# A change to a kernel

A Trainium2 kernel in Tile for eight cores. Each change is traced through the code before it is run; then its result is given, and at the end why.

## The inputs

From the reference program:

~~~python
kernel_name = 'mk_adj_ffn_d1_adj_r2_56a2d4'
~~~

The reference program's inputs, by name, type and shape, before any split over the cores:

~~~text
x: bfloat16 [8, 1024, 128]
adj: bfloat16 [8, 1024, 1024]
nodemask: bfloat16 [8, 1024]
L0_gnn_weight: bfloat16 [5, 128, 128]
L0_gnn_w_ih: bfloat16 [384, 128]
L0_gnn_w_hh: bfloat16 [384, 128]
L0_gnn_b_ih: bfloat16 [384]
L0_gnn_b_hh: bfloat16 [384]
L0_ffn_Wr: bfloat16 [128, 8]
L0_ffn_br: bfloat16 [8]
L0_ffn_W1: bfloat16 [8, 128, 256]
L0_ffn_b1: bfloat16 [8, 256]
L0_ffn_W2: bfloat16 [8, 256, 128]
L0_ffn_b2: bfloat16 [8, 128]
L0_ffn_gamma: bfloat16 [128]
L0_ffn_beta: bfloat16 [128]
~~~

## The kernel

This version passes the check below.

~~~python
import math
from concourse import bass, mybir
from concourse.kernels.custom_comms.operand import get_peer_info
from concourse.libnrt import PhysicalAddress, logical_to_physical_core_id
from concourse.masks import make_identity
ACT = mybir.ActivationFunctionType
ALU = mybir.AluOpType
AX = mybir.AxisListType
ENG = mybir.EngineType
BF = mybir.dt.bfloat16
F32 = mybir.dt.float32
U32 = mybir.dt.uint32
P = 128
N = 1024
NB = 8
NC = 4
CW = 256
E = 8
L = 5
CORES = [list(range(8))]
LN_EPS = 1e-5
EXP_LN_SET = "natural_log_exp_and_others"
def input_shard_spec():
    shard = ("core_a", "core_b", "hbm")
    return {
        "x": (shard, None, None),
        "adj": (shard, None, None),
        "nodemask": (shard, None),
    }
def chip_core(arm, rank):
    logical = arm.logical - arm.logical % 8 + rank
    return PhysicalAddress.from_phys(logical_to_physical_core_id(logical, arm.node_id_4), node_id=arm.node_id_4)
def send(nc, cc, arm, c, every, mine, out_v):
    rank = arm.logical % 8
    if rank:
        to = get_peer_info(arm.pa, chip_core(arm, 0))
        cc.remote_dma(
            every[:, rank, :], mine, remote_sem=cc.sems[c],
            pid=to.peer_pid, routing_id=to.peer_routing_id, dma_engine_mask=to.peer_dma_mask,
        )
        return
    cc.wait_entry_barrier(synchronizes=[every[:]])
    nc.sync.dma_start(out_v[c][:, 0], mine)
    inc = sum(bin(get_peer_info(chip_core(arm, r), arm.pa).peer_dma_mask).count("1") for r in range(1, 8))
    cc.wait_inc(cc.sems[c], inc, acquire=[every[:]])
    nc.sync.dma_start(out_v[c][:, 1:], every[:, 1:])
def kernel(tc, ins, outs):
    nc = tc.nc
    out = outs[0]
    mm = nc.tensor.matmul
    V = nc.vector
    S = nc.scalar
    G = nc.gpsimd
    with (
        tc.sbuf_pool(name="const", bufs=1) as const,
        tc.sbuf_pool(name="work", bufs=2) as work,
        tc.psum_pool(name="psum", bufs=1) as psum,
    ):
        def ps(tag, shape, dt=F32):
            return psum.tile(shape, dt, name="ps" + tag, tag=tag, bufs=2)
        S.preload_act_table(ACT.Sigmoid)
        load = nc.sync.dma_start
        xs = [const.tile([P, 2, 2, P], BF, name=f"xs{u}") for u in range(2)]
        for u in range(2):
            load(xs[u][:], ins["x"][0].rearrange("(c p b) d -> p c b d", c=NC, b=2)[:, 2 * u : 2 * u + 2])
        pieces = [(0, 2), (2, 4), (4, 6), (6, 7), (7, 8)]
        adj = [const.tile([P, hi - lo, N], BF, name=f"adj{lo}") for lo, hi in pieces]
        amat = [const.tile([P, hi - lo, N], BF, name=f"amat{lo}") for lo, hi in pieces]
        block = {b: amat[i][:, b - lo, :] for i, (lo, hi) in enumerate(pieces) for b in range(lo, hi)}
        adj_src = ins["adj"][0].rearrange("(b p) j -> p b j", p=P)
        def load_adj(i):
            lo, hi = pieces[i]
            load(adj[i][:], adj_src[:, lo:hi, :])
        wg = [const.tile([P, P], BF, name=f"wg{l}") for l in range(L)]
        wih = const.tile([P, 3, P], BF, name="wih")
        whh = const.tile([P, 3, P], BF, name="whh")
        bias_rows = const.tile([6, P], BF, name="bias_rows")
        load(wg[0][:], ins["L0_gnn_weight"][0])
        load_adj(0)
        load(whh[:], ins["L0_gnn_w_hh"].rearrange("(p g) d -> p g d", g=3))
        load(wih[:], ins["L0_gnn_w_ih"].rearrange("(p g) d -> p g d", g=3))
        load_adj(1)
        load(bias_rows[0:3, :], ins["L0_gnn_b_ih"].rearrange("(g c) -> g c", c=P))
        load(bias_rows[3:6, :], ins["L0_gnn_b_hh"].rearrange("(g c) -> g c", c=P))
        for i in range(2, 5):
            load_adj(i)
        for l in range(1, L):
            load(wg[l][:], ins["L0_gnn_weight"][l])
        rows = const.tile([1, 2 * P + E], BF, name="rows")
        load(rows[:, 0:P], ins["L0_ffn_gamma"][:].unsqueeze(0))
        load(rows[:, P : 2 * P], ins["L0_ffn_beta"][:].unsqueeze(0))
        load(rows[:, 2 * P :], ins["L0_ffn_br"][:].unsqueeze(0))
        wr = const.tile([P, E], BF, name="wr")
        load(wr[:], ins["L0_ffn_Wr"][:, :])
        b1r = const.tile([E, 2, P], BF, name="b1r")
        load(b1r[:], ins["L0_ffn_b1"].rearrange("e (g f) -> e g f", f=P))
        b2r = const.tile([E, P], BF, name="b2r")
        load(b2r[:], ins["L0_ffn_b2"][:, :])
        maskT = const.tile([P, N], BF, name="maskT")
        load(maskT[:], ins["nodemask"][:, :].broadcast_to([P, N]))
        w1 = const.tile([P, E, 2 * P], BF, name="w1")
        load(w1[:], ins["L0_ffn_W1"].rearrange("e d f -> d e f"))
        w2 = const.tile([P, E, 2, P], BF, name="w2")
        load(w2[:], ins["L0_ffn_W2"].rearrange("e (g f) d -> f e g d", f=P))
        warm_src = const.tile([P, 512], BF, name="warm_src")
        V.memset(warm_src[:], 0.0)
        ident = const.tile([P, P], BF, name="ident")
        make_identity(nc, ident[:])
        cr = const.tile([P, P + E], BF, name="cr")
        V.tensor_scalar(cr[:, 0:P], ident[:], -1.0 / P, None, op0=ALU.add)
        eps = const.tile([P, 1], F32, name="eps")
        V.memset(eps[:], LN_EPS)
        ones_row = const.tile([1, P], BF, name="ones_row")
        V.memset(ones_row[:], 1.0)
        ones_f = const.tile([P, P], F32, name="ones_f")
        G.memset(ones_f[:], 1.0)
        neghalf = const.tile([P, 4], F32, name="neghalf")
        G.memset(neghalf[:], -0.5)
        iota = const.tile([E, 1], F32, name="iota")
        G.iota(iota[:], pattern=[[0, 1]], base=0, channel_multiplier=1, allow_small_or_imprecise_dtypes=True)
        xT = [const.tile([P, CW], BF, name=f"xT{c}") for c in range(NC)]
        hT = [work.tile([P, CW], BF, name=f"hT{c}") for c in range(NC)]
        wihT = const.tile([P, 3, P], BF, name="wihT")
        whhT = const.tile([P, 3, P], BF, name="whhT")
        bias = const.tile([P, 6], F32, name="bias")
        brz = const.tile([P, 2], F32, name="brz")
        b1T = const.tile([P, 2, E], F32, name="b1T")
        gb = const.tile([P, 2 * P], BF, name="gb")
        def warm(n):
            pw = ps("M", [P, 512])
            for i in range(n):
                mm(pw[:], lhsT=warm_src[:, 0:P], rhs=warm_src[:], start=True, stop=True)
        late = []
        def late_weights():
            pc = ps("M", [P, 2 * E + E + 2 * P])
            for g in range(2):
                mm(pc[:, g * E : (g + 1) * E], lhsT=b1r[:, g, :], rhs=ident[0:E, 0:E], start=True, stop=True)
            mm(pc[:, 2 * E : 3 * E], lhsT=cr[:, 0:P], rhs=wr[:], start=True, stop=True)
            mm(pc[:, 3 * E :], lhsT=ones_row[:], rhs=rows[:, 0 : 2 * P], start=True, stop=True)
            late.append(pc)
        def late_weights_out():
            (pc,) = late
            S.copy(gb[:], pc[:, 3 * E :])
            V.tensor_copy(b1T[:].rearrange("p g e -> p (g e)"), pc[:, 0 : 2 * E])
            V.tensor_scalar(cr[:, P:], pc[:, 2 * E : 3 * E], 1.0 / N, None, op0=ALU.mult)
        x1T = [const.tile([P, CW], BF, name=f"x1T{c}") for c in range(NC)]
        hm = [const.tile([P, CW], BF, name=f"hm{c}") for c in range(NC)]
        mcols = [maskT[:, c * CW : (c + 1) * CW] for c in range(NC)]
        def message(l, c, h):
            pm = ps("M", [P, 2, P])
            for k in range(2):
                mm(pm[:, k, :], lhsT=h[c][:, k * P : (k + 1) * P], rhs=wg[l][:], start=True, stop=True)
            ms = work.tile([P, 2, P], BF, name=f"ms{c}")
            return ms, pm
        def message_out(on_dve, ms, pm):
            if on_dve:
                V.tensor_copy(ms[:], pm[:])
            else:
                S.copy(ms[:], pm[:])
        def aggregate(pa, j, c, ms, ks=(0, 1)):
            for k in ks:
                mm(
                    pa[j][:], lhsT=ms[:, k, :], rhs=block[2 * c + k][:, j * 512 : (j + 1) * 512],
                    start=(c == 0 and k == 0), stop=(c == NC - 1 and k == 1),
                )
        def gate_rz(c, h):
            prz = ps("RZ", [P, 2, CW])
            mm(prz[:, 0, :], lhsT=whhT[:, 0, :], rhs=h[c][:], start=True, stop=False, skip_group_check=True)
            mm(prz[:, 1, :], lhsT=whhT[:, 1, :], rhs=h[c][:], start=False, stop=False, skip_group_check=True)
            return prz
        def gate_n(c, h):
            pih = ps("IH", [P, 2, CW])
            mm(pih[:, 1, :], lhsT=whhT[:, 2, :], rhs=h[c][:], start=True, stop=True, skip_group_check=True)
            return pih
        def gate_i(prz, pih, ag):
            mm(prz[:, 0, :], lhsT=wihT[:, 0, :], rhs=ag[:], start=False, stop=False, skip_group_check=True)
            mm(prz[:, 1, :], lhsT=wihT[:, 1, :], rhs=ag[:], start=False, stop=True, skip_group_check=True)
            mm(pih[:, 0, :], lhsT=wihT[:, 2, :], rhs=ag[:], start=False, stop=True, skip_group_check=True)
        def agg_out(pa, c):
            a = work.tile([P, CW], BF, name=f"ag{c}")
            S.copy(a[:], pa[c // 2][:, (c % 2) * CW : (c % 2 + 1) * CW])
            return a
        def sig(c, prz):
            r = work.tile([P, CW], BF, name=f"r{c}")
            z = work.tile([P, CW], BF, name=f"z{c}")
            S.activation(r[:], prz[:, 0, :], ACT.Sigmoid, bias=brz[:, 0:1])
            S.activation(z[:], prz[:, 1, :], ACT.Sigmoid, bias=brz[:, 1:2])
            return r, z
        def keep(l, c, z, h):
            zh = work.tile([P, CW], BF, name=f"zh{c}")
            G.tensor_tensor(zh[:], z[:], (hm if l == L - 1 else h)[c][:], op=ALU.mult)
            if l == L - 1:
                zx = work.tile([P, CW], BF, name=f"zx{c}")
                G.tensor_tensor(zx[:], zh[:], xT[c][:], op=ALU.add)
                return zx
            return zh
        def dve_t(c, pih, r):
            t = work.tile([P, CW], BF, name=f"t{c}")
            V.scalar_tensor_tensor(t[:], pih[:, 1, :], bias[:, 5:6], r[:], op0=ALU.add, op1=ALU.mult)
            return t
        def dve_t2(c, pih, t):
            t2 = work.tile([P, CW], BF, name=f"t2{c}")
            V.tensor_tensor(t2[:], pih[:, 0, :], t[:], op=ALU.add)
            return t2
        def comp(l, c, z):
            zc = work.tile([P, CW], BF, name=f"zc{c}")
            V.tensor_scalar(zc[:], z[:], -1.0, 1.0, op0=ALU.mult, op1=ALU.add)
            if l == L - 1:
                zcm = work.tile([P, CW], BF, name=f"zcm{c}")
                V.tensor_tensor(zcm[:], zc[:], mcols[c], op=ALU.mult)
                return zcm
            return zc
        def tanh(c, t2):
            nn = work.tile([P, CW], BF, name=f"nn{c}")
            S.activation(nn[:], t2[:], ACT.Tanh, bias=bias[:, 2:3])
            return nn
        def dve2(c, zc, nn):
            v = work.tile([P, CW], BF, name=f"v{c}")
            V.tensor_tensor(v[:], zc[:], nn[:], op=ALU.mult)
            return v
        def dve3(l, c, v, zh):
            dst = x1T[c] if l == L - 1 else work.tile([P, CW], BF, name=f"hT{c}")
            V.tensor_tensor(dst[:], v[:], zh[:], op=ALU.add)
            return dst
        w2c = const.tile([P, E, 2, 2 * P], BF, name="w2c")
        b2c = const.tile([E, 2 * P], BF, name="b2c")
        def times_gamma(lo, hi):
            n = hi - lo
            V.tensor_tensor(
                w2c[:, lo:hi, :, P:].rearrange("f e g d -> f (e g) d"),
                w2c[:, lo:hi, :, 0:P].rearrange("f e g d -> f (e g) d"),
                gb[:, 0:P].unsqueeze(1).broadcast_to([P, 2 * n, P]), op=ALU.mult,
            )
        def experts_centre(l):
            lo = 2 * l
            src = w2[:, lo : lo + 2].rearrange("f e g d -> f (e g) d")
            nm = work.tile([P, 4], F32, name="nm")
            V.tensor_reduce(nm[:], src, axis=AX.X, op=ALU.add)
            V.tensor_scalar(nm[:], nm[:], 1.0 / P, None, op0=ALU.mult)
            V.tensor_tensor(
                w2c[:, lo : lo + 2, :, 0:P].rearrange("f e g d -> f (e g) d"), src,
                nm[:].unsqueeze(2).broadcast_to([P, 4, P]), op=ALU.subtract,
            )
            if l:
                times_gamma(lo - 2, lo)
            if l == 3:
                times_gamma(lo, lo + 2)
            if l == 2:
                nb = work.tile([E, 1], F32, name="nb")
                V.tensor_reduce(nb[:], b2r[:], axis=AX.X, op=ALU.add)
                V.tensor_scalar(nb[:], nb[:], -1.0 / P, None, op0=ALU.mult)
                V.tensor_scalar(b2c[:, 0:P], b2r[:], nb[:], None, op0=ALU.add)
                V.tensor_tensor(b2c[:, P:], b2c[:, 0:P], gb[0:E, 0:P], op=ALU.mult)
        xcn = [const.tile([P, 2, 2 * P], BF, name=f"xcn{c}") for c in range(NC)]
        lgt = const.tile([P, NC, 2, E], F32, name="lgt")
        mvx = const.tile([P, NC, 2, 2], F32, name="mvx")
        rstd = const.tile([P, NC, 2], F32, name="rstd")
        x1v = [t[:].rearrange("d (p b) -> d b p", b=2) for t in x1T]
        pxn = [None] * NC
        def ln2_center(c):
            pxn[c] = ps("M" if c < 2 else "A", [P, 2, P + E])
            for b in range(2):
                mm(pxn[c][:, b, :], lhsT=x1v[c][:, b, :], rhs=cr[:], start=True, stop=True)
        def ln2_square(c, blocks, on_dve):
            for b in blocks:
                if on_dve:
                    st = work.tile([P, 6], F32, name="stx")
                    V.bn_stats(st[:], pxn[c][:, b, 0:P])
                    V.bn_aggr(mvx[:, c, b, :], st[:])
                else:
                    junk = work.tile([P, P], BF, name="junk")
                    S.activation(
                        junk[:], pxn[c][:, b, 0:P], ACT.Square, scale=P**-0.5, accum_out=mvx[:, c, b, 1:2]
                    )
        def ln2_logit(c):
            V.tensor_copy(lgt[:, c], pxn[c][:, :, P:])
        def ln2_out(c):
            S.copy(xcn[c][:, :, 0:P], pxn[c][:, :, 0:P])
        ordered = tc.manual_schedule(engines={ENG.PE, ENG.Activation, ENG.DVE, ENG.Pool})
        ordered.__enter__()
        def convert(i):
            V.tensor_scalar(amat[i][:], adj[i][:], 0.0, None, op0=ALU.not_equal)
        def token_slots(t):
            return t.rearrange("d (p b) -> d b p", b=2)
        def transposed(src):
            px = ps("IH", [P, 2, CW])
            for i in range(2):
                for b in range(2):
                    mm(token_slots(px[:, i, :])[:, b, :], lhsT=src[:, i, b, :], rhs=ident[:], start=True, stop=True)
            return px
        def gate_weights(src):
            pt = ps("RZ", [P, 3 * P])
            for g in range(3):
                mm(
                    pt[:].rearrange("d (p g) -> d g p", g=3)[:, g, :], lhsT=src[:, g, :], rhs=ident[:],
                    start=True, stop=True,
                )
            return pt
        stx = [const.tile([P, 2, 2, 6], F32, name=f"st0{u}") for u in range(2)]
        mv0 = [const.tile([P, 2, 2, 2], F32, name=f"mv0{u}") for u in range(2)]
        rs0 = [const.tile([P, 2, 2], F32, name=f"rs0{u}") for u in range(2)]
        xn0 = [const.tile([P, 2, 2, P], BF, name=f"xn0{u}") for u in range(2)]
        blocks = [(i, b) for i in range(2) for b in range(2)]
        nm0 = [const.tile([P, 2, 2], F32, name=f"nm0{u}") for u in range(2)]
        def x_stats(u):
            for i, b in blocks:
                V.bn_stats(stx[u][:, i, b, :], xs[u][:, i, b, :])
        def x_aggr(u):
            for i, b in blocks:
                V.bn_aggr(mv0[u][:, i, b, :], stx[u][:, i, b, :])
            ve = work.tile([P, 2, 2], F32, name="ve0")
            V.tensor_scalar(ve[:], mv0[u][:, :, :, 1], LN_EPS, None, op0=ALU.add)
            G.tensor_tensor(rs0[u][:], ve[:], neghalf[:].rearrange("p (i b) -> p i b", i=2), op=ALU.pow)
        def x_shift(u):
            V.scalar_tensor_tensor(
                nm0[u][:], mv0[u][:, :, :, 0], -1.0, rs0[u][:], op0=ALU.mult, op1=ALU.mult
            )
        def x_normal(u):
            for i, b in blocks:
                S.activation(
                    xn0[u][:, i, b, :], xs[u][:, i, b, :], ACT.Identity,
                    bias=nm0[u][:, i, b : b + 1], scale=rs0[u][:, i, b : b + 1],
                )
        def h_start(u, px):
            for i in range(2):
                V.tensor_copy(hT[2 * u + i][:], px[:, i, :])
        warm(8)
        ms = [None] * NC
        pa = [ps("A", [P, 512]) for j in range(2)]
        x_stats(0)
        x_aggr(0)
        x_stats(1)
        x_shift(0)
        x_normal(0)
        px0 = transposed(xn0[0])
        warm(2)
        x_aggr(1)
        convert(0)
        x_shift(1)
        h_start(0, px0)
        x_normal(1)
        for c in range(2):
            ms[c], pm = message(0, c, hT)
            message_out(False, ms[c], pm)
        h_start(1, transposed(xn0[1]))
        pt = gate_weights(whh)
        S.copy(whhT[:].rearrange("d g c -> d (g c)"), pt[:])
        aggregate(pa, 0, 0, ms[0])
        for c in range(2, NC):
            ms[c], pm = message(0, c, hT)
            message_out(False, ms[c], pm)
        pt = gate_weights(wih)
        S.copy(wihT[:].rearrange("d g c -> d (g c)"), pt[:])
        aggregate(pa, 1, 0, ms[0])
        convert(1)
        for u in range(2):
            px = transposed(xs[u])
            for i in range(2):
                S.copy(xT[2 * u + i][:], px[:, i, :])
        pb = ps("M", [P, 6])
        mm(pb[:], lhsT=bias_rows[:], rhs=ident[0:6, 0:6], start=True, stop=True)
        V.tensor_copy(bias[:], pb[:])
        V.tensor_tensor(brz[:], bias[:, 0:2], bias[:, 3:5], op=ALU.add)
        aggregate(pa, 0, 1, ms[1])
        aggregate(pa, 1, 1, ms[1])
        rz = [None] * NC
        ih = [None] * NC
        for c in range(2):
            rz[c] = gate_rz(c, hT)
            ih[c] = gate_n(c, hT)
        convert(2)
        aggregate(pa, 0, 2, ms[2])
        aggregate(pa, 1, 2, ms[2])
        convert(3)
        aggregate(pa, 0, 3, ms[3], ks=(0,))
        aggregate(pa, 1, 3, ms[3], ks=(0,))
        convert(4)
        aggregate(pa, 0, 3, ms[3], ks=(1,))
        for l in range(L):
            last = l == L - 1
            ag = [agg_out(pa, 0), agg_out(pa, 1), None, None]
            new = [None] * NC
            if l:
                rz[0] = gate_rz(0, hT)
                ih[0] = gate_n(0, hT)
                gate_i(rz[0], ih[0], ag[0])
                gate_i(rz[1], ih[1], ag[1])
                aggregate(pa, 1, 2, ms[2], ks=(1,))
                aggregate(pa, 1, 3, ms[3])
            else:
                aggregate(pa, 1, 3, ms[3], ks=(1,))
                gate_i(rz[0], ih[0], ag[0])
                gate_i(rz[1], ih[1], ag[1])
            r0, z0 = sig(0, rz[0])
            t0 = dve_t(0, ih[0], r0)
            t20 = dve_t2(0, ih[0], t0)
            r1, z1 = sig(1, rz[1])
            t1 = dve_t(1, ih[1], r1)
            zh0 = keep(l, 0, z0, hT)
            zh1 = keep(l, 1, z1, hT)
            zc0 = comp(l, 0, z0)
            nn0 = tanh(0, t20)
            t21 = dve_t2(1, ih[1], t1)
            ag[2] = agg_out(pa, 2)
            ag[3] = agg_out(pa, 3)
            nn1 = tanh(1, t21)
            rz[2] = gate_rz(2, hT)
            rz[3] = gate_rz(3, hT)
            ih[2] = gate_n(2, hT)
            gate_i(rz[2], ih[2], ag[2])
            v0 = dve2(0, zc0, nn0)
            zc1 = comp(l, 1, z1)
            new[0] = dve3(l, 0, v0, zh0)
            nms = [None] * NC
            if not last:
                nms[0], pm0 = message(l + 1, 0, new)
            ih[3] = gate_n(3, hT)
            gate_i(rz[3], ih[3], ag[3])
            v1 = dve2(1, zc1, nn1)
            new[1] = dve3(l, 1, v1, zh1)
            if not last:
                message_out(True, nms[0], pm0)
            r2, z2 = sig(2, rz[2])
            r3, z3 = sig(3, rz[3])
            zh2 = keep(l, 2, z2, hT)
            zh3 = keep(l, 3, z3, hT)
            if l == L - 2:
                for c in range(2):
                    G.tensor_tensor(hm[c][:], new[c][:], mcols[c], op=ALU.mult)
            if not last:
                nrz = [None] * NC
                nih = [None] * NC
                npa = [ps("A", [P, 512]) for j in range(2)]
                aggregate(npa, 0, 0, nms[0])
                nms[1], pm1 = message(l + 1, 1, new)
                message_out(False, nms[1], pm1)
                aggregate(npa, 1, 0, nms[0])
                aggregate(npa, 0, 1, nms[1])
                aggregate(npa, 1, 1, nms[1])
            else:
                ln2_center(0)
                ln2_center(1)
                ln2_square(0, (0, 1), False)
            t2 = dve_t(2, ih[2], r2)
            t22 = dve_t2(2, ih[2], t2)
            t3 = dve_t(3, ih[3], r3)
            zc2 = comp(l, 2, z2)
            nn2 = tanh(2, t22)
            t23 = dve_t2(3, ih[3], t3)
            zc3 = comp(l, 3, z3)
            if last:
                ln2_square(1, (0, 1), False)
            nn3 = tanh(3, t23)
            v2 = dve2(2, zc2, nn2)
            new[2] = dve3(l, 2, v2, zh2)
            v3 = dve2(3, zc3, nn3)
            new[3] = dve3(l, 3, v3, zh3)
            if l == L - 2:
                for c in range(2, NC):
                    G.tensor_tensor(hm[c][:], new[c][:], mcols[c], op=ALU.mult)
            if not last:
                nms[2], pm2 = message(l + 1, 2, new)
                message_out(False, nms[2], pm2)
                nrz[1] = gate_rz(1, new)
                nih[1] = gate_n(1, new)
                nms[3], pm3 = message(l + 1, 3, new)
                message_out(False, nms[3], pm3)
                if l == 0:
                    late_weights()
                    late_weights_out()
                aggregate(npa, 0, 2, nms[2])
                aggregate(npa, 0, 3, nms[3])
                aggregate(npa, 1, 2, nms[2], ks=(0,))
                hT, ms, pa, rz, ih = new, nms, npa, nrz, nih
                experts_centre(l)
        S.preload_act_table_set(EXP_LN_SET)
        ln2_center(2)
        ln2_center(3)
        x1b = [const.tile([P, 4, P], BF, name=f"x1b{q}") for q in range(2)]
        px1 = []
        for q in range(2):
            px = ps("IH", [P, 4, P], BF)
            for i in range(2):
                for b in range(2):
                    nc.tensor.transpose(px[:, 2 * i + b, :], x1v[2 * q + i][:, b, :], ident[:])
            px1.append(px)
        def x1_natural(q):
            V.tensor_tensor(x1b[q][:], px1[q][:], gb[:, P:].unsqueeze(1).broadcast_to([P, 4, P]), op=ALU.add)
        ln2_square(2, (0, 1), False)
        ln2_square(3, (0,), True)
        ln2_square(3, (1,), False)
        lnv = work.tile([P, NC * 2], F32, name="lnv")
        S.activation(lnv[:], mvx[:, :, :, 1].rearrange("p c b -> p (c b)"), ACT.Ln, bias=eps[:])
        S.activation(rstd[:].rearrange("p c b -> p (c b)"), lnv[:], ACT.Exp, scale=-0.5)
        for c in range(NC):
            ln2_logit(c)
        x1_natural(0)
        prod = work.tile([P, NC * 2, E], F32, name="prod")
        V.tensor_tensor(
            prod[:], lgt[:].rearrange("p c b e -> p (c b) e"),
            rstd[:].rearrange("p c b -> p (c b)").unsqueeze(2).broadcast_to([P, NC * 2, E]), op=ALU.mult,
        )
        part = work.tile([P, E], F32, name="part")
        V.tensor_reduce(part[:], prod[:].rearrange("p s e -> p e s"), axis=AX.X, op=ALU.add)
        pl = ps("RZ", [P, E])
        mm(pl[:], lhsT=ones_row[:], rhs=rows[:, 2 * P :], start=True, stop=False)
        mm(pl[:], lhsT=ones_f[:], rhs=part[:], start=False, stop=True)
        dg = [const.tile([P, 2, P], BF, name=f"dg{c}") for c in range(NC)]
        xn2T = [const.tile([P, 2, CW], BF, name=f"xn2T{q}") for q in range(2)]
        def diagonal(c):
            eng = G if c == 3 else V
            for b in range(2):
                eng.tensor_scalar(dg[c][:, b, :], ident[:], rstd[:, c, b : b + 1], None, op0=ALU.mult)
        def normal(q):
            pn = ps("RZ", [P, 2, CW])
            for i in range(2):
                for b in range(2):
                    c = 2 * q + i
                    mm(
                        pn[:, i, b * P : (b + 1) * P], lhsT=xcn[c][:, b, 0:P], rhs=dg[c][:, b, :],
                        start=True, stop=True,
                    )
            S.copy(xn2T[q][:], pn[:])
        def xcn_gamma(c):
            V.tensor_tensor(
                xcn[c][:, :, P:], xcn[c][:, :, 0:P], gb[:, 0:P].unsqueeze(1).broadcast_to([P, 2, P]), op=ALU.mult
            )
        for c in range(NC):
            ln2_out(c)
        diagonal(3)
        x1_natural(1)
        diagonal(0)
        nmx = work.tile([P, 1], F32, name="nmx")
        V.tensor_reduce(nmx[:], pl[:], axis=AX.X, op=ALU.max, negate=True)
        ex = work.tile([P, E], F32, name="ex")
        sm = work.tile([P, 1], F32, name="sm")
        S.activation(ex[:], pl[:], ACT.Exp, bias=nmx[:], accum_out=sm[:])
        S.preload_act_table(ACT.Gelu)
        ri = work.tile([P, 1], F32, name="ri")
        V.reciprocal(ri[:], sm[:])
        rw = work.tile([P, E], F32, name="rw")
        V.tensor_scalar(rw[:], ex[:], ri[:], None, op0=ALU.mult)
        rwall = work.tile([P, 8, E], F32, name="rwall")
        with tc.collective(replica_groups=CORES, shared_outs=[rwall[:]], sems=1) as cc:
            inc = cc.remote_dma_broadcast_einops(rwall[:], rw[:], remote_sem=cc.sems[0], repeat="R p f -> S p R f")
            cc.wait_inc(cc.sems[0], inc, acquire=[rwall[:]])
        cap = float(math.ceil(8 * N * 1.25 / E)) / N
        rwc = work.tile([P, E], F32, name="rwc")
        diagonal(1)
        V.tensor_scalar(rwc[:], rw[:], cap, None, op0=ALU.mult)
        diagonal(2)
        xcn_gamma(0)
        warm(2)
        normal(0)
        normal(1)
        warm(2)
        every = [const.tile([P, 8, CW], BF, name=f"every{c}") for c in range(NC)]
        sends = tc.collective(replica_groups=CORES, shared_outs=[t[:] for t in every], sems=NC)
        cs = sends.__enter__()
        tot = work.tile([P, E], F32, name="tot")
        V.tensor_reduce(tot[:], rwall[:].rearrange("p r e -> p e r"), axis=AX.X, op=ALU.add)
        sc = work.tile([P, E], F32, name="sc")
        V.reciprocal(sc[:], tot[:])
        ss = work.tile([P, E], F32, name="ss")
        V.scalar_tensor_tensor(ss[:], sc[:], 1.0 / cap, rwc[:], op0=ALU.min, op1=ALU.mult)
        top = work.tile([P, 8], F32, name="top")
        V.max(top[:], ss[:])
        idx = work.tile([P, 8], U32, name="idx")
        V.max_index(idx[:], top[:], ss[:])
        sh = work.tile([P, E], F32, name="sh")
        V.tensor_scalar(sh[:], top[:], top[:, 0:1], None, op0=ALU.subtract)
        th = work.tile([P, E], F32, name="th")
        S.activation(th[:], sh[:], ACT.Tanh, scale=0.5)
        def expert(engine, k):
            return nc.values_load(
                idx[0:1, k : k + 1], engines=[engine], min_val=0, max_val=E - 1,
                skip_runtime_bounds_check_because="max_index of a row of 8 values is within 0..7",
            )
        e_pe = [expert(ENG.PE, 0), None]
        e_ac = [expert(ENG.Activation, k) for k in range(2)]
        e_dv = [expert(ENG.DVE, k) for k in range(2)]
        idf = work.tile([E, 2], F32, name="idf")
        V.tensor_copy(idf[:], idx[0:E, 0:2])
        hot = work.tile([E, 2], F32, name="hot")
        V.tensor_tensor(hot[:], idf[:], iota[:].broadcast_to([E, 2]), op=ALU.is_equal)
        dn = work.tile([P, E], F32, name="dn")
        V.tensor_scalar(dn[:], th[:], -1.0, 1.0, op0=ALU.mult, op1=ALU.add)
        V.reciprocal(dn[:], dn[:])
        ex2 = work.tile([P, E], F32, name="ex2")
        sm2 = work.tile([P, 1], F32, name="sm2")
        V.scalar_tensor_tensor(ex2[:], th[:], 1.0, dn[:], op0=ALU.add, op1=ALU.mult, accum_out=sm2[:])
        ri2 = work.tile([P, 1], F32, name="ri2")
        V.reciprocal(ri2[:], sm2[:])
        df = work.tile([P, 1], F32, name="df")
        V.tensor_scalar(df[:], ex2[:, 0:1], ex2[:, 1:2], ri2[:], op0=ALU.subtract, op1=ALU.mult)
        hid = [const.tile([P, 4, 512], BF, name=f"hid{q}") for q in range(2)]
        pf = [[], []]
        def first(q):
            for k in range(2):
                if e_pe[k] is None:
                    e_pe[k] = expert(ENG.PE, k)
                for f in range(2):
                    p1 = ps("RZ" if f == 0 else "IH", [P, 512])
                    mm(
                        p1[:],
                        lhsT=w1[:, bass.ds(e_pe[k], 1), f * P : (f + 1) * P].rearrange("p o f -> p (o f)"),
                        rhs=xn2T[q][:].rearrange("p i q -> p (i q)"), start=True, stop=True,
                    )
                    pf[q].append(p1)
        first(0)
        warm(4)
        def gelu(c, n):
            q, lo = c // 2, (c % 2) * CW
            k, f = n // 2, n % 2
            S.activation(
                hid[q][:, n, lo : lo + CW], pf[q][n][:, lo : lo + CW], ACT.Gelu,
                bias=b1T[:, f, bass.ds(e_ac[k], 1)],
            )
        t2w = work.tile([P, 1], F32, name="t2w")
        for n in range(3):
            gelu(0, n)
        S.activation(t2w[:], df[:], ACT.Tanh, scale=0.5)
        gelu(0, 3)
        for n in range(4):
            gelu(1, n)
        xcn_gamma(1)
        tw = work.tile([P, 2], F32, name="tw")
        V.tensor_scalar(tw[:, 0:1], t2w[:], 0.5, 0.5, op0=ALU.mult, op1=ALU.add)
        V.tensor_scalar(tw[:, 1:2], t2w[:], -0.5, 0.5, op0=ALU.mult, op1=ALU.add)
        w2s = []
        for k in range(2):
            wk = work.tile([P, 2, 2 * P], BF, name=f"w2s{k}")
            V.tensor_scalar(
                wk[:].unsqueeze(1), w2c[:, bass.ds(e_dv[k], 1), :, :], tw[:, k : k + 1], None, op0=ALU.mult
            )
            w2s.append(wk)
        wc = work.tile([E, 2], F32, name="wc")
        V.tensor_tensor(wc[:], hot[:], tw[0:E, :], op=ALU.mult)
        wcol = work.tile([E, 1], BF, name="wcol")
        V.tensor_tensor(wcol[:], wc[:, 0:1], wc[:, 1:2], op=ALU.add)
        xcn_gamma(2)
        xcn_gamma(3)
        py = [None] * NC
        def second(c):
            q, lo = c // 2, (c % 2) * CW
            py[c] = ps("A" if c < 2 else "M", [P, 2, 2 * P])
            for b in range(2):
                mm(
                    py[c][:, b, :], lhsT=dg[c][:, b, :], rhs=xcn[c][:, b, :],
                    start=(b == 0), stop=False, skip_group_check=True,
                )
            for b in range(2):
                mm(
                    py[c][:, b, :], lhsT=wcol[:].broadcast_to([E, P]), rhs=b2c[:],
                    start=False, stop=False, skip_group_check=True,
                )
            for n in range(4):
                for b in range(2):
                    mm(
                        py[c][:, b, :], lhsT=hid[q][:, n, lo + b * P : lo + (b + 1) * P],
                        rhs=w2s[n // 2][:, n % 2, :], start=False, stop=(n == 3), skip_group_check=True,
                    )
        out_v = out.rearrange("r (c p b) d -> c p r (b d)", c=NC, b=2)
        r3 = [None] * NC
        def ln3_stats(c):
            st = work.tile([P, 2, 6], F32, name="st")
            mv = work.tile([P, 2, 2], F32, name="mv")
            for b in range(2):
                V.bn_stats(st[:, b, :], py[c][:, b, 0:P])
            for b in range(2):
                V.bn_aggr(mv[:, b, :], st[:, b, :])
            r3[c] = work.tile([P, 2], F32, name="r3")
            ve = work.tile([P, 2], F32, name="ve")
            V.tensor_scalar(ve[:], mv[:, :, 1], LN_EPS, None, op0=ALU.add)
            G.tensor_tensor(r3[c][:], ve[:], neghalf[:, 0:2], op=ALU.pow)
        def ln3_out(c):
            q, i = c // 2, c % 2
            fin = work.tile([P, 2, P], BF, name=f"fin{c}")
            for b in range(2):
                V.scalar_tensor_tensor(
                    fin[:, b, :], py[c][:, b, P:], r3[c][:, b : b + 1], x1b[q][:, 2 * i + b, :],
                    op0=ALU.mult, op1=ALU.add,
                )
            flat = fin[:].rearrange("p b d -> p (b d)")
            for arm in tc.SwitchCoreId([ENG.Pool, ENG.SP]):
                send(nc, cs, arm, c, every[c], flat, out_v)
        second(0)
        first(1)
        second(1)
        for c in range(2, NC):
            for n in range(4):
                gelu(c, n)
            second(c)
        ln3_stats(0)
        for c in range(NC):
            if c + 1 < NC:
                ln3_stats(c + 1)
            ln3_out(c)
        sends.__exit__(None, None, None)
        ordered.__exit__(None, None, None)
~~~

## The check

Each version is built for the chip and then run in the instruction-level simulator with its race detector on. The run must end, and the outputs must be finite and agree with the reference within bounds. A version can fail by a data race, a semaphore race, a deadlock, NaN or inf, wrong values, a read of memory that it has not written, or a refusal by the build. The simulator fills memory that was never written with NaN and refuses most reads of bytes that still belong to an earlier tile. Tile gives a tile its slot at its first write; tiles of one tag take their slots in the order in which the code first writes them, while other ready work may be reordered; a deadlock over slots is found when the kernel is built. The race detector takes semaphore waits and drains, with what follows from them, as order. Queue order serves between TensorE's matmuls and transposes, except in the row-tile case below; on another engine it does not order a compute instruction's write after an earlier compute instruction's read, whatever the distance. It also counts as data races, when nothing orders them, two engines on one PSUM bank and 32-partition quadrant, reads included; two matmuls from different row tiles of one tiling mode into one bank and quadrant; and two Pool instructions in which different Q7 cores both read or both write the same 16 partitions, the cores being counted from each operand's start partition. A wait on an engine's compute instruction covers its earlier compute instructions. Most reads of SBUF or PSUM bytes last written under another tensor's name are refused, padding included.

## Change 1, to the kernel above

~~~diff
--- before.py
+++ after.py
@@ -58,7 +58,7 @@
     ):
         def ps(tag, shape, dt=F32):
             return psum.tile(shape, dt, name="ps" + tag, tag=tag, bufs=2)
-        S.preload_act_table(ACT.Sigmoid)
+        S.preload_act_table_set(EXP_LN_SET)
         load = nc.sync.dma_start
         xs = [const.tile([P, 2, 2, P], BF, name=f"xs{u}") for u in range(2)]
         for u in range(2):
@@ -282,8 +282,8 @@
             V.tensor_scalar(amat[i][:], adj[i][:], 0.0, None, op0=ALU.not_equal)
         def token_slots(t):
             return t.rearrange("d (p b) -> d b p", b=2)
-        def transposed(src):
-            px = ps("IH", [P, 2, CW])
+        def transposed(src, tag="IH"):
+            px = ps(tag, [P, 2, CW])
             for i in range(2):
                 for b in range(2):
                     mm(token_slots(px[:, i, :])[:, b, :], lhsT=src[:, i, b, :], rhs=ident[:], start=True, stop=True)
@@ -301,25 +301,20 @@
         rs0 = [const.tile([P, 2, 2], F32, name=f"rs0{u}") for u in range(2)]
         xn0 = [const.tile([P, 2, 2, P], BF, name=f"xn0{u}") for u in range(2)]
         blocks = [(i, b) for i in range(2) for b in range(2)]
-        nm0 = [const.tile([P, 2, 2], F32, name=f"nm0{u}") for u in range(2)]
         def x_stats(u):
             for i, b in blocks:
                 V.bn_stats(stx[u][:, i, b, :], xs[u][:, i, b, :])
         def x_aggr(u):
             for i, b in blocks:
                 V.bn_aggr(mv0[u][:, i, b, :], stx[u][:, i, b, :])
-            ve = work.tile([P, 2, 2], F32, name="ve0")
-            V.tensor_scalar(ve[:], mv0[u][:, :, :, 1], LN_EPS, None, op0=ALU.add)
-            G.tensor_tensor(rs0[u][:], ve[:], neghalf[:].rearrange("p (i b) -> p i b", i=2), op=ALU.pow)
-        def x_shift(u):
-            V.scalar_tensor_tensor(
-                nm0[u][:], mv0[u][:, :, :, 0], -1.0, rs0[u][:], op0=ALU.mult, op1=ALU.mult
-            )
+            ln0 = work.tile([P, 2, 2], F32, name="ln0")
+            S.activation(ln0[:], mv0[u][:, :, :, 1], ACT.Ln, bias=eps[:])
+            S.activation(rs0[u][:], ln0[:], ACT.Exp, scale=-0.5)
         def x_normal(u):
-            for i, b in blocks:
-                S.activation(
-                    xn0[u][:, i, b, :], xs[u][:, i, b, :], ACT.Identity,
-                    bias=nm0[u][:, i, b : b + 1], scale=rs0[u][:, i, b : b + 1],
+            for i, b in reversed(blocks):
+                (G if i and b else V).tensor_scalar(
+                    xn0[u][:, i, b, :], xs[u][:, i, b, :], mv0[u][:, i, b, 0:1], rs0[u][:, i, b : b + 1],
+                    op0=ALU.subtract, op1=ALU.mult,
                 )
         def h_start(u, px):
             for i in range(2):
@@ -330,33 +325,30 @@
         x_stats(0)
         x_aggr(0)
         x_stats(1)
-        x_shift(0)
+        x_aggr(1)
+        S.preload_act_table(ACT.Sigmoid)
         x_normal(0)
-        px0 = transposed(xn0[0])
-        warm(2)
-        x_aggr(1)
+        x_normal(1)
+        px = transposed(xn0[0])
+        for i in range(2):
+            S.copy(hT[i][:], px[:, i, :])
+        px = transposed(xn0[1])
         convert(0)
-        x_shift(1)
-        h_start(0, px0)
-        x_normal(1)
         for c in range(2):
             ms[c], pm = message(0, c, hT)
             message_out(False, ms[c], pm)
-        h_start(1, transposed(xn0[1]))
-        pt = gate_weights(whh)
-        S.copy(whhT[:].rearrange("d g c -> d (g c)"), pt[:])
+        for i in range(2):
+            V.tensor_copy(hT[2 + i][:], px[:, i, :])
         aggregate(pa, 0, 0, ms[0])
         for c in range(2, NC):
             ms[c], pm = message(0, c, hT)
             message_out(False, ms[c], pm)
+        aggregate(pa, 1, 0, ms[0])
+        pt = gate_weights(whh)
+        V.tensor_copy(whhT[:].rearrange("d g c -> d (g c)"), pt[:])
+        convert(1)
         pt = gate_weights(wih)
         S.copy(wihT[:].rearrange("d g c -> d (g c)"), pt[:])
-        aggregate(pa, 1, 0, ms[0])
-        convert(1)
-        for u in range(2):
-            px = transposed(xs[u])
-            for i in range(2):
-                S.copy(xT[2 * u + i][:], px[:, i, :])
         pb = ps("M", [P, 6])
         mm(pb[:], lhsT=bias_rows[:], rhs=ident[0:6, 0:6], start=True, stop=True)
         V.tensor_copy(bias[:], pb[:])
@@ -371,6 +363,10 @@
         convert(2)
         aggregate(pa, 0, 2, ms[2])
         aggregate(pa, 1, 2, ms[2])
+        for u in range(2):
+            px = transposed(xs[u], "M")
+            for i in range(2):
+                S.copy(xT[2 * u + i][:], px[:, i, :])
         convert(3)
         aggregate(pa, 0, 3, ms[3], ks=(0,))
         aggregate(pa, 1, 3, ms[3], ks=(0,))
~~~

### Trace

1. The hunks in order.
   - The top preload becomes `S.preload_act_table_set(EXP_LN_SET)`.
   - `transposed` takes a PSUM tag, with default IH.
   - `nm0`, `ve0`, the Pool pow and `x_shift` go. `x_aggr` gains `ln0` [P,2,2] F32 and two ACT instructions, Ln and Exp, that write `rs0[u]`.
   - `x_normal` moves from ACT to DVE, with block (1,1) on Pool.
   - The start sequence is reordered. `hT[0]`, `hT[1]` are copied by ACT and `hT[2]`, `hT[3]` by DVE. `whhT` is copied by DVE, and one `warm(2)` goes.
   - The `xT` transposes move after `aggregate(pa, 1, 2, ms[2])` and use tag M.

2. Tables. Does each activation find its set? Ln and Exp run under `EXP_LN_SET`, which the Trainium skill's ScalarE page lists as holding both. `S.preload_act_table(ACT.Sigmoid)` follows both `x_aggr` calls, and ACT is in `manual_schedule`. Every later start instruction on ACT is a copy, and copy is filler in every set. The sigmoid set also lists tanh, so the layer loop has what it had before.

3. Values of `rs0`. Input `mv0[u][:, :, :, 1]` is [P,2,2] with a step of 2, and `ln0` and `rs0[u]` are [P,2,2]. `bias=eps[:]` is [P,1] holding 1e-5, memset by DVE above. Thus ln0 = ln(var+1e-5), and the second instruction gives exp(-0.5·ln0), equal to (var+1e-5)^-0.5. A constant row gives ln(1e-5) ≈ -11.5, which is finite. The old form was x·rs + (-mean·rs); the new one is (x-mean)·rs, the same function.

4. Who writes each byte? Four `bn_aggr` calls fill all four (i,b) cells of `mv0[u]` before Ln. Exp writes all of `rs0[u]`. `ln0` gets two slots from `work`, one each for u=0 and u=1, so there is no reuse. `xn0[u]` receives (1,1) from Pool, then (1,0), (0,1), (0,0) from DVE. All four are written before `transposed(xn0[u])`, under their own name. `nm0` has no reader left; `h_start` is defined but never called.

5. Legality on Pool. `G.tensor_scalar` reads `xs` (BF16) and two [P,1] scalars, both F32, and writes BF16, all in SBUF. No PSUM operand is present. Every operand starts at partition 0, so core k handles its own 16 partitions and different cores never meet. `mv0` comes from DVE and `rs0` from ACT; both are cross-engine dependencies that Tile turns into waits. The reads by Pool and DVE of the same tiles write nothing, and their output columns are disjoint. The DVE instructions have the same two scalars at one quadrant, so no mixed-quadrant pair appears.

6. Tag IH. Tiles in order: px of `xn0[0]` (slot 0), px of `xn0[1]` (slot 1), `ih[0]` (slot 0), `ih[1]` (slot 1). Slot 0 is freed by ACT's copies into `hT[0]` and `hT[1]`, slot 1 by DVE's copies into `hT[2]` and `hT[3]`. Could the rebinding of `px` make the second loop read the wrong tile? Between `px = transposed(xn0[1])` and `V.tensor_copy(hT[2 + i][:], px[:, i, :])` the lines assign `ms[c], pm` only, so `px` is still the second tile.

7. Tag RZ. pt of whh (slot 0), pt of wih (slot 1), `rz[0]` (slot 0), `rz[1]` (slot 1). DVE frees slot 0 with the `whhT` copy, ACT frees slot 1 with the `wihT` copy. `pt` is rebound only after the first copy is traced.

8. Tag M. warm (0), pm c=0 (1), c=1 (0), c=2 (1), c=3 (0), `pb` (1), xT px u=0 (0), u=1 (1), then the layer-0 `nms[0]` message (0). Releases: ACT `message_out` for each pm, DVE `bias` copy for `pb`, ACT `xT` copies for the two px. [P,2,CW] F32 is 2048 bytes, one bank; four tags by two slots make eight banks, unchanged.

9. Can the fixed queue orders close a cycle?
   - ACT: Ln0, Exp0, Ln1, Exp1, table, hT0, hT1, ms0, ms1, ms2, ms3, wihT, four xT copies, agg_out.
   - DVE: stats0, aggr0, stats1, aggr1, normals, convert(0), hT2, hT3, whhT, convert(1), bias, brz, convert(2), convert(3), convert(4).
   - PE: warm, two transposes, messages 0 and 1, aggregate(0,0), messages 2 and 3, aggregate(1,0), whh, wih, pb, aggregates of ms1, gates, aggregates of ms2, xT transposes, aggregates of ms3.

   DVE's normals wait for Exp1, which waits only for aggr1, earlier on DVE. Message 2 waits for hT2, behind convert(0), which needs only the adj load. Message 2's slot 1 waits for ms0's copy, earlier on ACT. `whhT` on DVE waits for PE's whh after aggregate(1,0), which needs convert(0) and ms0, both earlier. Nothing before whh on PE needs convert(1). `pb` takes slot 1 from ms2's copy. The first xT tile takes slot 0 from ms3's copy. The second waits for `bias`, ahead of convert(2). agg_out sits behind the xT copies on ACT, and those need PE work that precedes the ms3 aggregates. No edge points backward.

10. PSUM sharing. Does any bank see two engines unordered? px of `xn0[0]` is read by ACT only and px of `xn0[1]` by DVE only, each after its four matmuls and in separate slots. The PSUM page of the Trainium skill makes same-bank access by two engines an error, but Tile's dependencies put the readers after the writers, and reuse waits for the readers. `transposed` uses `start=True` on disjoint columns with nothing accumulated, so clearing bits loses no data. The M banks are not the A banks, so the open `pa` groups keep their bits.

11. Late readers of moved data. `xT[c]` is first read in `keep` at l=4, long after its copies. `whhT` is read in `gate_rz` and `gate_n` after the DVE copy; `wihT` in `gate_i`. `hT[0]` is read by `message` after ACT's copy. `neghalf` still feeds `ln3_stats`. `block[0]` and `block[1]` come from convert(0), issued before the first aggregate.

12. Weighing. The riskiest new access is the split of `xn0[u]` between Pool and DVE, with `rs0` from ACT. It is closed by `transposed` reading tracked tiles whose four blocks are all written. No order cycle closes: nothing before whh on PE needs `convert(1)`, which stands behind the DVE `whhT` copy. No fault was met; the forecast is a pass, with residual doubt about the builder's handling of the early table preload.

Verdict before the run: it passes the check (chance of passing: 90 in 100).

### Result

The version passed the check.

## Why change 1 passed

A near version deadlocked:

~~~text
concourse.bass_interp.DeadlockException: Deadlock detected!
Tile psIH_331 (needed by I-332, InstMatmult from kernel.py::289) is waiting for a slot of tag 'IH' of pool 'psum' (bufs=2); all of that tag's slots are held by psIH_319, psIH_324.
If the tiles on a line above must be live at the same time, raise bufs= for their tag or give some of them another tag.
Core 0, ins I-333, InstMatmult from kernel.py::289 deadlocked waiting for instruction I-332, InstMatmult from kernel.py::289 to start in instruction I-333
Core 0, ins I-334, InstMatmult from kernel.py::289 deadlocked waiting for instruction I-333, InstMatmult from kernel.py::289 to start in instruction I-334
[cut]
~~~

From that version to this one:

~~~diff
--- before.py
+++ after.py
@@ -283,6 +283,6 @@
         def token_slots(t):
             return t.rearrange("d (p b) -> d b p", b=2)
-        def transposed(src):
-            px = ps("IH", [P, 2, CW])
+        def transposed(src, tag="IH"):
+            px = ps(tag, [P, 2, CW])
             for i in range(2):
                 for b in range(2):
@@ -365,5 +365,5 @@
         aggregate(pa, 1, 2, ms[2])
         for u in range(2):
-            px = transposed(xs[u])
+            px = transposed(xs[u], "M")
             for i in range(2):
                 S.copy(xT[2 * u + i][:], px[:, i, :])
~~~

The change moves the `xT` transposes from before the gates to after `aggregate(pa, 1, 2, ms[2])`, and that is where it could most easily break. By then `ih[0]` and `ih[1]` from `gate_n` hold both IH slots, since `ps` gives every tag `bufs=2`. Their last readers, `dve_t` and `dve_t2`, come after `gate_i`, which PE issues later, in the layer loop. A third IH tile at that place therefore has to wait on PE for a slot that only later PE work can free, because PE is under `manual_schedule`.

`px = transposed(xs[u], "M")` avoids this. By order of first write, the two px tiles take M slots whose earlier tiles are the `ms3` source and `pb`. These are freed by `message_out` and by `V.tensor_copy(bias[:], pb[:])`, neither of which needs later PE work.

The near version has `transposed(xs[u])`, hence tag IH. Its message shows just that: a matmul's IH tile waiting while two IH tiles hold all the slots, and the next matmuls stuck behind it. The message gives only tile names, but the two holders must be `ih[0]` and `ih[1]`: they are the last two IH tiles that PE writes before the `xT` transposes. The rule on slots comes from the message and from `bufs=2`.

The trace in hindsight. Steps 6 and 8 decided it: step 6 lists IH as two px tiles and then `ih[0]`, `ih[1]`, and step 8 puts the `xT` tiles in M and names their releases; step 9 closes the order. Step 8's count holds: six M tiles (warm, four pm, `pb`) precede the first `xT` tile, so `pb` is in slot 1, u=0 in slot 0 and u=1 in slot 1. The pass shows that the build accepts the early table preload; a chip was not run.

To carry over. When PSUM transposes move later in a hand-ordered PE stream, check which tiles hold both slots of their tag at the new place, and whether the readers that free them depend on matmuls queued behind.
